# A change to a kernel

A Trainium2 kernel in raw Bass. Each change is traced through the code before it is run; then its result is given, and at the end why.

## The inputs

From the reference program:

~~~python
kernel_name = 'mk_flamingo_gated_d1_seqx_r2_65f1e9'
~~~

The reference program's inputs, by name, type and shape:

~~~text
x: float32 [8, 512, 512]
ctx_1024: float32 [8, 512, 512]
g_xattn: float32 [1]
g_ffn: float32 [1]
L0_xattn_w_igate: float32 [4, 1536]
L0_xattn_b_igate: float32 [4]
L0_xattn_w_fgate: float32 [4, 1536]
L0_xattn_b_fgate: float32 [4]
L0_xattn_ln_weight: float32 [512]
L0_ffn_Wg: float32 [8, 512]
L0_ffn_W1: float32 [8, 512, 2048]
L0_ffn_b1: float32 [8, 2048]
L0_ffn_W2: float32 [8, 2048, 512]
L0_ffn_b2: float32 [8, 512]
~~~

## The kernel

This version passes the check below. Parts that the changes do not touch are left out, as marked.

~~~python
from contextlib import ExitStack
import concourse.bass as bass
from concourse import mybir
# ... lines 4 to 9 stand in the diff
P = 128
B, S, D = 8, 512, 512
NH = 4
DH = D // NH
ST = S // P
KT = D // P
E = 8
HID = 2048
HT = HID // P
TOK = B * S
TT = TOK // P
TOPK = 2
CAP = int(round(TOPK * TOK * 1.05 / E))
HI = -(-CAP // P)
RT = 2 * -(-CAP // (2 * HI))
CT = 3
NC = HI // CT
CW = CT * RT
assert HI == CT * NC and CW <= 512 and CAP <= HI * RT
PAD = P
NQ = TOPK * TT
LN_EPS = 1e-5
NORM_EPS = 1e-6
SCORE_SCALE = float(DH) ** -0.5
# ... lines 34 to 42 stand in the diff
    def __init__(self, engine, signal, turn=0, per_turn=0):
        self.engine, self.sem, self.turn, self.per_turn, self.n = engine, signal, turn, per_turn, 0
    def __call__(self, ins):
        self.n += 1
        ins.then_inc(self.sem, 1)
        self.engine.wait_ge(self.sem, self.turn * self.per_turn + self.n)
    def closed(self):
        assert self.n == self.per_turn, (self.sem, self.n)
def build(nc, x, ctx_in, g_xattn, g_ffn, w_ig, b_ig, w_fg, b_fg, ln_w, w_router, w1, b1, w2, b2, out):
# ... lines 52 to 57 stand in the diff
    stack = ExitStack()
    with stack:
        def sb(name, shape, dt=F32, where=stack):
            return where.enter_context(nc.sbuf_tensor(name, shape, dt))
        def sem(name):
            return stack.enter_context(nc.semaphore(name))
        PS = stack.enter_context(nc.psum_tensor("PS", [P, 8, 512], F32))
# ... lines 65 to 91 stand in the diff
        tanh_x = sb("tanh_x", [P, 1], F32, a_mem)
        wrouter = sb("wrouter", [P, KT, QUAD], F32, a_mem)
# ... lines 94 to 125 left out
        x_hi = sb("x_hi", [P, NC, KT, CW], F32R)
# ... lines 127 to 133 left out
        weight_now = sb("weight_now", [P, HI])
        rows_add = [sb(f"rows_add{t}", [P, 1], I32) for t in range(CT)]
        rows_turn = sb("rows_turn", [P, HI], I32)
# ... lines 137 to 141 left out
        pool_const = sem("pool_const")
# ... lines 143 to 145 left out
        v_setup = sem("v_setup")
# ... lines 147 to 153 left out
        front_copied = sem("front_copied")
# ... lines 155 to 178 left out
        head_copied = sem("head_copied")
# ... lines 180 to 188 left out
        logits_copied = sem("logits_copied")
# ... lines 190 to 192 left out
        b_chain = sem("b_chain")
        b_sub = sem("b_sub")
# ... lines 195 to 202 stand in the diff
        raw_in = [sem(f"raw_in{i}") for i in range(2)]
        w_upper = sem("w_upper")
        w_ready = sem("w_ready")
        row_in = [sem(f"row_in{i}") for i in range(3)]
        rows_turned = sem("rows_turned")
        x_upper = sem("x_upper")
# ... lines 209 to 215 left out
        y_ready = sem("y_ready")
# ... lines 217 to 221 left out
        weight_copied = sem("weight_copied")
        V, A, G, T = nc.vector, nc.scalar, nc.gpsimd, nc.tensor
# ... lines 224 to 235 left out
        READ = [-3, -1, -1, 0]
# ... lines 237 to 242 left out
            return b[0] * (2 * each) + (b[1] * each + more)
        def at_own(b, each, more):
# ... lines 245 to 259 stand in the diff
        STEPS = NC * HT
        TURN_AT = {c * HT + 7 + 2 * t: CT * c + t for c in range(NC) for t in range(CT)}
        AHEAD = 2
        def turns_of(n, last):
# ... lines 264 to 272 left out
        def wait_past(eng, signal, value):
            if not isinstance(value, int) or value > 0:
                eng.wait_ge(signal, value)
        def wait_apart(eng, signal, value):
            if isinstance(value, int):
                return wait_past(eng, signal, value)
            eng.wait_ge(signal, value)
            eng.sem_inc(passed, 1)
        def wait_step(eng, e, n):
            c, j = divmod(n, HT)
            if j == HT - 1:
                eng.wait_ge(y_tile, e * HI + CT * (c + 1))
            else:
                eng.wait_ge(y_step, e * (NC * (HT - 1)) + (c * (HT - 1) + j + 1))
# ... lines 287 to 294 left out
        def _(sp):
# ... lines 296 to 308 left out
            def store_maxima(b):
                wait_apart(sp, max_made, at(b, 1, 1))
                sp.dma_start(maxima_dram[number(b)].rearrange("(h s) -> h s", h=NH), g_max[:, :]).then_inc(max_out, 16)
# ... lines 312 to 317 left out
            def store_x1(b):
                p = b[1] % 2
                wait_apart(sp, x1_made, START + at(b, 1, 1))
                sp.dma_start(out_rows[number(b)], x_back[p][:, :, :]).then_inc(x1_stored[p], 16)
            def store_xn(b):
                wait_apart(sp, xn_made, START + at(b, 1, 1))
                sp.dma_start(xn_rows[number(b)], xn[:, :, :]).then_inc(xn_stored, 16)
            def slot(b):
                ahead, front, back, last = near(b, 2), near(b, 1), near(b, -1), near(b, -2)
# ... lines 327 to 334 left out
            sp.wait_ge(pool_const, 1)
            sp.dma_start(wload[0:NH, :], w_fg).then_inc(const_in, 16)
            sp.dma_start(wload[NH:GR, :], w_ig).then_inc(const_in, 16)
            sp.dma_start(gate_bias[:, 0:NH], b_fg.partition_broadcast(P)).then_inc(const_in, 16)
            sp.dma_start(gate_bias[:, NH:GR], b_ig.partition_broadcast(P)).then_inc(const_in, 16)
            sp.dma_start(rload[:, :], w_router).then_inc(const_in, 16)
            sp.dma_start(bload[:, :], b1.rearrange("e (j p) -> (e j) p", p=P)).then_inc(const_in, 16)
            sp.dma_start(tanh_x[:, :], g_xattn.partition_broadcast(P)).then_inc(const_in, 16)
            sp.dma_start(tanh_f[:, :], g_ffn.partition_broadcast(P)).then_inc(const_in, 16)
# ... lines 344 to 349 stand in the diff
                slot((i, 2))
                slot((i, 3))
            for b in range(B - 2, B):
# ... lines 353 to 363 left out
            for g in range(HT // 2):
                if g == HT // 4:
# ... lines 366 to 371 stand in the diff
            with sp.Fori(0, E - 1) as e:
                load_b2(e)
# ... lines 374 to 376 left out
            sp.wait_ge(y_added, 16 * HI * E)
            for p in range(2):
# ... lines 379 to 384 stand in the diff
            for s in from_start:
                pool.sem_inc(s, START)
            G.memset(zeros[:, :], 0.0).then_inc(pool_const, 1)
            G.memset(ones[:, :], 1.0).then_inc(pool_const, 1)
            pool.wait_ge(pool_const, 2)
            G.affine_select(out=ident[:, :], in_=ones[:, 0:P], compare_op=ALU.is_equal, fill=0.0, base=0,
                            pattern=[[-1, P]], channel_multiplier=1).then_inc(pool_const, 1)
            G.memset(wgate[:, :, :], 0.0)
            G.memset(wrouter[:, :, :], 0.0)
            for p in range(2):
                G.memset(vs[p][:, :, :, DH:VW], 1.0)
            G.affine_select(out=upper[:, :], in_=ones[:, 0:P], compare_op=ALU.is_gt, fill=0.0, base=0,
# ... lines 397 to 407 stand in the diff
            def mask(b, h):
                wait_apart(pool, decay_made, at(b, 4, h + 1))
                diag = decay[h % 2][:, :, :].rearrange("p t s -> p (t s)")
                diag = bass.AP(diag.tensor, diag.offset, [list(diag.ap[0]), [S + P, ST], [1, P]])
                G.affine_select(out=diag, in_=diag, compare_op=ALU.is_ge, fill=0.0, base=0,
                                pattern=[[0, ST], [1, P]], channel_multiplier=-1).then_inc(decay_masked, 1)
# ... lines 414 to 424 left out
            def first_rests(tiles):
                for j in tiles:
                    pool.wait_ge(w_upper, j + 1)
                    G.tensor_tensor(w_lo[:, w_at(j), 0:D].rearrange("p (k c) -> p k c", k=KT), raw_w1(j),
                                    w_hi[:, w_at(j), 0:D].bitcast(F32).rearrange("p (k c) -> p k c", k=KT), ALU.subtract)
# ... lines 430 to 440 stand in the diff
            pool.wait_ge(pad_stored, 16)
            pool.wait_ge(const_in, 16 * N_CONST)
            def gather(rows, ring, free):
                if free is not None:
                    wait_apart(pool, rows_turned, free)
                G.indirect_dma_start(out=gathered[0:RT, ring, :], out_offset=None, in_=xn_dram[:, :],
                                     in_offset=bass.IndirectOffsetOnAxis(ap=rows[0:RT, :], axis=0)
                                     ).then_inc(row_in[ring], 16)
            def add_rows(e, u, ordered=True):
                wait_apart(pool, y_ready, START + e * HI + (u + 1))
                if u > 0 and ordered:
                    wait_apart(pool, y_added, e * (16 * HI) + 16 * u)
# ... lines 453 to 462 stand in the diff
                G.tensor_copy(rows_turn[:, 0:turns], slot_row[:, bass.ds(e * HI + CT, turns)]).then_inc(turn_rows_copied, 1)
                wait_apart(pool, turn_rows_copied, e + 1)
                for c in range(NC):
# ... lines 466 to 476 stand in the diff
        def _(pe):
            pe.wait_ge(const_in, 16 * N_CONST)
            pe.wait_ge(pool_const, 4)
            for k in range(3 * KT):
                T.transpose(PS[:, SCORE, k * GR:(k + 1) * GR], wload[:, k * P:(k + 1) * P], ident[0:GR, 0:GR])
            for k in range(KT):
                T.transpose(PS[:, SCORE + 1, k * E:(k + 1) * E], rload[:, k * P:(k + 1) * P], ident[0:E, 0:E])
            T.transpose(PS[:, SCORE + 2, 0:P], bload[:, :], ident[:, :]).then_inc(weights_turned, 1)
            def turn_front(b, pos):
# ... lines 486 to 490 left out
                wait_past(pe, front_copied, at(b, 8, pos - 1))
                if pos == 1 and b[1] >= 3:
                    pe.wait_ge(logits_copied, START + at(b, 1, -3))
                for k in range(KT):
                    rows = qn[:, t, k * P:(k + 1) * P] if pos < ST else vs[p][:, t, k, 0:DH]
                    ins = T.transpose(PS[:, TURN + pos % 2, k * P:(k + 1) * P], rows, ident[:, :])
                ins.then_inc(front_turned, 1)
            def gate_products(b):
                p = b[1] % 2
                pe.wait_ge(front_copied, at(b, 8, 8))
                wait_past(pe, top_made, at(b, 1, 0))
                if b[1] >= 2:
                    pe.wait_ge(back_copied, START + at(b, 4, -8))
# ... lines 504 to 530 left out
            def scores(b, h):
                p = b[1] % 2
                for place, t in enumerate(SCORE_ORDER):
                    wait_past(pe, scored, at(b, 16, 4 * h + READ[place]))
                    T.matmul(score_ps[t], kT[p][:, h, t * P:(t + 1) * P], qT[p][:, h, t * P:S],
                             start=True, stop=True).then_inc(scores_made, 1)
            def outputs(b, h):
                p = b[1] % 2
                wait_past(pe, head_copied, at(b, 4, h))
# ... lines 540 to 547 left out
            def turn_back(b, t, spread):
                pe.wait_ge(xn_made, START + at(b, 1, 1))
                if t == 0:
                    pe.wait_ge(top_made, columns_before(b, 3))
                if t == 0 or not spread:
                    pe.wait_ge(back_copied, START + at(b, 4, t))
# ... lines 554 to 556 left out
            def router_products(b):
                pe.wait_ge(back_copied, START + at(b, 4, 4))
                pe.wait_ge(front_copied, min(b[1] + 4, B) * 8 if isinstance(b[0], int) else at(b, 8, 32))
                pe.wait_ge(logits_copied, START + at(b, 1, 0))
                for k in range(KT):
                    ins = T.matmul(PS[k * QUAD:(k + 1) * QUAD, TURN + 1, :], wrouter[:, k, :], xnT[:, k, :], start=True, stop=True)
                ins.then_inc(router_summed, 1)
            def turn_logits(b):
                wait_apart(pe, router_copied, at(b, 1, 1))
# ... lines 566 to 571 stand in the diff
                when(b, scores, 0)
                when(front, turn_front, 3)
                when(last, turn_back, 0, spread)
                when(front, turn_front, 4)
                when(front, turn_front, 5)
                when(last, turn_back, 1, spread)
                when(front, turn_front, 6)
                when(front, turn_front, 7)
# ... lines 580 to 595 stand in the diff
                when(front, turn_maxima)
# ... lines 597 to 602 left out
            with pe.Fori(0, (B - 4) // 2) as i:
                slot((i, 2))
# ... lines 605 to 620 stand in the diff
                    wait_apart(pe, x_ready, copied)
# ... lines 622 to 628 stand in the diff
                c, j = n // HT % NC, n % HT
                if j == 0:
                    pe.wait_ge(x_ready, e * HI + CT * (n // HT + 1))
                if n // HT % NC == 0:
# ... lines 633 to 640 left out
            def expert(e, last):
                def second_layer(n):
                    c, j = divmod(n, HT)
                    pe.wait_ge(h_split, e * STEPS + (n + 1))
                    for t in range(CT):
                        if j == 0:
                            pe.wait_ge(y_taken, START + e * HI + (CT * (c - 1) + t + 1))
                        for a, (h, w) in enumerate(((h_hi, w_hi), (h_hi, w_lo), (h_lo, w_hi))):
                            ins = T.matmul(PS[0:RT, YB + t, :], h[:, n % 3, t * RT:(t + 1) * RT], w[:, w_at(j), D:2 * D],
                                           start=(j == 0 and a == 0), stop=(j == HT - 1 and a == 2))
                        if j == HT - 1:
                            ins.then_inc(y_tile, 1)
                    if j < HT - 1:
                        ins.then_inc(y_step, 1)
                for n in range(STEPS):
                    if n + AHEAD < STEPS or not last:
                        first_layer(e, n + AHEAD)
                    for m in turns_of(n, last):
                        turn_rows(m % CT, (m + 1) % 2, e * (16 * NC) + 16 * (m // CT + 2), e * HI + (m + 2))
                    second_layer(n)
# ... lines 661 to 666 left out
        def _(act):
# ... lines 668 to 720 left out
            def slot(b, chain):
                ahead, front, back, last = near(b, 2), near(b, 1), near(b, -1), near(b, -2)
# ... lines 723 to 762 left out
            A.activation(tanh_f[:, :], tanh_f[:, :], ACT.Tanh).then_inc(tanh_made, 1)
# ... lines 764 to 775 left out
            def upper_x(c, t, bank, turned):
                act.wait_ge(rows_turned, turned)
                A.copy(x_hi[:, c, :, t * RT:(t + 1) * RT],
                       PS[:, XB + bank, :].rearrange("p (k c) -> p k c", k=KT)[:, :, 0:RT]).then_inc(x_upper, 1)
            def upper_w(j, raw_arrived, free=None):
# ... lines 781 to 786 left out
                A.copy(w_hi[:, w_at(j), D:2 * D], raw_w2(j)).then_inc(w_upper, 1)
            def first_w(tiles):
                for j in tiles:
                    upper_w(j, 32 * (j // 4 + 1))
            act.wait_ge(head_summed, NH * B)
# ... lines 792 to 797 left out
            first_w(EARLY[:4])
# ... lines 799 to 817 stand in the diff
                if n % STEPS == 0:
                    if n > 0:
                        act.wait_ge(h_upper, e * STEPS + n)
                    A.copy(b1_now[:, :], b1_all[:, bass.ds(e * HT + n // STEPS * HT, HT)]).then_inc(b1_copied, 1)
# ... lines 822 to 824 left out
                    act.wait_ge(h_split, e * STEPS + (n - 2))
# ... lines 826 to 836 stand in the diff
                        next_w(n - (STEPS - HT + 3))
                if not last:
# ... lines 839 to 845 stand in the diff
        def _(dve):
            link = Chain(dve, v_setup)
            V_SLOT = 23
            def newton(kind, b, n, chain):
                v, y, w = (small[kind][:, k, 0:n] for k in (2, 3, 4))
                dve.wait_ge(seed_made[kind], at(b, 1, 1))
# ... lines 852 to 854 left out
            def row_stats(kind, src, chain):
# ... lines 856 to 858 left out
                dve.sem_inc(passed, 1)
# ... lines 860 to 863 left out
                V.tensor_scalar(small[kind][:, 2, 0:ST], small[kind][:, 1, 0:ST], LN_EPS, None, ALU.add).then_inc(var_made[kind], 1)
# ... lines 865 to 875 left out
            def gates_first(b, chain):
# ... lines 877 to 880 left out
                V.scalar_tensor_tensor(g_t[:, :, :], f, -1.0, f, ALU.mult, ALU.max).then_inc(abs_made, 1)
# ... lines 882 to 915 left out
            def back_stats(b, chain):
# ... lines 917 to 933 left out
                V.tensor_scalar(head_plane(2), head_plane(7), LN_EPS, None, ALU.add).then_inc(var_made[1], 1)
            def back_norm(b, chain):
                newton(1, b, NHT, chain)
                chain(V.tensor_tensor(head_plane(9), head_plane(3), head_plane(5), ALU.mult))
                V.scalar_tensor_tensor(head_plane(8), head_plane(6), -1.0, head_plane(9), ALU.mult, ALU.mult).then_inc(scales_made, 1)
            def residual(b, half, chain):
# ... lines 940 to 946 left out
                for t in tiles:
                    mine = x_back[b[1] % 2][:, t, :].rearrange("p (h c) -> p h c", h=NH)
# ... lines 949 to 951 left out
            def second_stats(b, chain):
                dve.wait_ge(x1_made, START + at(b, 1, 1))
                row_stats(2, x_back[b[1] % 2], chain)
            def second_norm(b, chain):
                newton(2, b, ST, chain)
                dve.wait_ge(back_turned, START + at(b, 4, 0))
# ... lines 958 to 961 left out
            def copy_logits(b):
# ... lines 963 to 976 stand in the diff
                when(b, head_stats, 0)
# ... lines 978 to 982 left out
                when(b, weigh, 3)
# ... lines 984 to 994 stand in the diff
            link(V.tensor_copy(wrouter[:, :, 0:E], PS[:, SCORE + 1, 0:KT * E].rearrange("p (k e) -> p k e", e=E)))
            link(V.tensor_reduce(fold[:, :], ident[:, :].rearrange("p (q g) -> p g q", q=P // QUAD)[:, 0:GR, :], AX.X, ALU.add))
            link(V.tensor_copy(b1_all[:, :], PS[:, SCORE + 2, 0:P]))
            dve.wait_ge(tanh_made, 1)
            link(V.tensor_scalar(gvec[:, :], gvec[:, :], 1.0, tanh_x[:, 0:1], ALU.add, ALU.mult))
            dve.sem_inc(consts_ready, 1)
# ... lines 1001 to 1008 left out
            for b in range(B - 2, B):
                slot((0, b), link)
# ... lines 1011 to 1075 stand in the diff
                                w_hi[:, w_at(j), 0:D].bitcast(F32).rearrange("p (k c) -> p k c", k=KT), ALU.subtract)
                V.tensor_tensor(w_lo[:, w_at(j), D:2 * D], raw_w2(j), w_hi[:, w_at(j), D:2 * D].bitcast(F32), ALU.subtract)\
                    .then_inc(w_ready, 1)
            def rest_of_x(c, t, bank, count):
                dve.wait_ge(x_upper, count)
                V.tensor_tensor(x_lo[:, c, :, t * RT:(t + 1) * RT], PS[:, XB + bank, :].rearrange("p (k c) -> p k c", k=KT)[:, :, 0:RT],
                                x_hi[:, c, :, t * RT:(t + 1) * RT].bitcast(F32), ALU.subtract).then_inc(x_ready, 1)
            for p in range(2):
                dve.wait_ge(x1_stored[p], START + 16 * (B // 2))
            dve.wait_ge(pad_stored, 16)
            dve.wait_ge(xn_stored, 16 * (B + 1))
            for t in range(CT):
                rest_of_x(0, t, t % 2, t + 1)
            def split_hidden(e, n):
                dve.wait_ge(h_upper, e * STEPS + (n + 1))
# ... lines 1091 to 1099 stand in the diff
                        dve.wait_ge(y_tile, e * HI + (u + 1))
                        if u == 0:
                            dve.wait_ge(b2_in, e * 16 + 16)
                        if c == 0:
                            dve.wait_ge(rows_free, START + e)
                        else:
# ... lines 1106 to 1111 stand in the diff
                        dve.wait_ge(y_taken, START + e * HI + (u + 1))
                        V.tensor_scalar(y_out[0:RT, t, :], y_out[0:RT, t, :], weight_now[0:RT, u:u + 1], None,
                                        ALU.mult).then_inc(y_ready, 1)
                def next_w(j):
                    rest_of_w(j, e * HT + (HT + j + 1))
                for n in range(AHEAD, STEPS if last else STEPS + AHEAD):
                    split_hidden(e, n)
                    for m in turns_of(n - AHEAD, last):
                        rest_of_x(*x_place(m), (m + 1) % 2, e * HI + (CT + m + 1))
                    if n > HT and n % HT == AHEAD - 1:
                        take(n // HT - 1)
                    if not last and n >= STEPS - HT + 3:
                        next_w(n - (STEPS - HT + 3))
                    if n > HT and n % HT == AHEAD - 1:
                        weigh_rows(n // HT - 1)
                    if n > STEPS:
                        next_w(HT - 1)
                if last:
                    take(NC - 1)
                    weigh_rows(NC - 1)
# ... lines 1132 to 1153 left out
~~~

## The check

Each version is built for the chip and then run in the instruction-level simulator with its race detector on. The run must end, and the outputs must be finite and agree with the reference within bounds. A version can fail by a data race, a semaphore race, a deadlock, NaN or inf, wrong values, a read of memory that it has not written, or a refusal by the build. The simulator fills memory that was never written with NaN and refuses most reads of bytes that still belong to an earlier tile.

## Change 1, to the kernel above

~~~diff
--- before.py
+++ after.py
@@ -4,6 +4,7 @@
 F32 = mybir.dt.float32
 F32R = mybir.dt.float32r
 I32 = mybir.dt.int32
+BF16 = mybir.dt.bfloat16
 ALU = mybir.AluOpType
 ACT = mybir.ActivationFunctionType
 AX = mybir.AxisListType
@@ -34,9 +35,10 @@
 VW = DH + 2
 GR = 2 * NH
 QUAD = 32
-DROPPED = 1000.0
+DROPPED = 1000.0 * RT
 LOWEST = -3.0e38
-QG = 8
+RING = 8
+GROUPS = ((0, 4), (4, 7), (7, 8))
 ROUND = 1.5 * 2 ** 23
 START = 3
 class Chain:
@@ -52,6 +54,7 @@
     x_rows = x.rearrange("b (t p) d -> b p t d", p=P)
     ctx_rows = ctx_in.rearrange("b (t p) (h c) -> b t p h c", p=P, h=NH)
     xn_dram = nc.dram_tensor("xn_rows", (TOK + PAD, D), F32, kind="Internal").ap()
+    prob_dram = nc.dram_tensor("prob_rows", (TOK + PAD, E), F32, kind="Internal").ap()
     maxima_dram = nc.dram_tensor("maxima_rows", (B, NH * S), F32, kind="Internal").ap()
     out_rows = out[0:TOK, :].rearrange("(b t p) d -> b p t d", b=B, p=P)
     xn_rows = xn_dram[0:TOK, :].rearrange("(b t p) d -> b p t d", b=B, p=P)
@@ -65,27 +68,29 @@
         ident = sb("ident", [P, P])
         b1_all = sb("b1_all", [P, E * HT])
         slot_row = sb("slot_row", [P, E * HI], I32)
-        slot_weight = sb("slot_weight", [P, E * HI])
+        logits = sb("logits", [P, TT, E])
+        soft = sb("soft", [P, 2, TT])
+        tanh_f = sb("tanh_f", [P, 1])
+        slot_prob = sb("slot_prob", [P, NC, CT, E])
         a_mem = ExitStack()
         ones = sb("ones", [P, S], F32, a_mem)
-        logits = sb("logits", [P, TT, E], F32, a_mem)
-        tanh_f = sb("tanh_f", [P, 1], F32, a_mem)
-        iota_e = sb("iota_e", [P, NQ, E], F32, a_mem)
+        iota_e = sb("iota_e", [P, E], F32, a_mem)
         iota_p = sb("iota_p", [P, P], F32, a_mem)
         token = sb("token", [P, NQ], F32, a_mem)
+        slot_at = sb("slot_at", [P, E * HI], F32, a_mem)
         upper = sb("upper", [P, P], F32, a_mem)
+        upper_b = sb("upper_b", [P, P], BF16, a_mem)
+        ones_b = sb("ones_b", [P, P], BF16, a_mem)
         pad_row = sb("pad_row", [P, 1], F32, a_mem)
-        prob = sb("prob", [P, TT, E], F32, a_mem)
-        work = sb("work", [P, NQ, E], F32, a_mem)
-        chosen = sb("chosen", [P, NQ, E], F32, a_mem)
-        base = sb("base", [P, NQ, E], F32, a_mem)
+        work = sb("work", [P, 2, TT // 2, E], F32, a_mem)
+        chosen = sb("chosen", [P, TT, TOPK, E], BF16, a_mem)
+        picked = sb("picked", [P, TT // 2, TOPK, E], F32, a_mem)
+        carry = sb("carry", [P, TOPK * E], F32, a_mem)
         rb = sb("rb", [P, 8, NQ], F32, a_mem)
-        row_f = sb("row_f", [P, E * HI], F32, a_mem)
-        b_mem = a_mem.enter_context(ExitStack())
-        one_lo = sb("one_lo", [P, 2, QG, P], F32, b_mem)
-        one_hi = sb("one_hi", [P, 2, QG, E * HI], F32, b_mem)
-        hi_vals = sb("hi_vals", [P, 2, QG, 2, E * HI], F32, b_mem)
-        b_mem.close()
+        second = sb("second", [P, E * HI], F32, a_mem)
+        filled = sb("filled", [P, E * HI], F32, a_mem)
+        one_lo = sb("one_lo", [P, RING, P], F32, a_mem)
+        one_hi = sb("one_hi", [P, RING, E * HI], F32, a_mem)
         zeros = sb("zeros", [P, D], F32, a_mem)
         gate_bias = sb("gate_bias", [P, GR], F32, a_mem)
         not_after = sb("not_after", [P, P], F32, a_mem)
@@ -195,8 +200,10 @@
         b_exp = sem("b_exp")
         choice_made = sem("choice_made")
         ranks_made = sem("ranks_made")
-        one_hi_made = sem("one_hi_made")
-        rows_spread = sem("rows_spread")
+        carry_made = sem("carry_made")
+        prob_made = sem("prob_made")
+        prob_stored = sem("prob_stored")
+        prob_in = [sem(f"prob_in{c}") for c in range(NC)]
         onehot_made = sem("onehot_made")
         onehot_used = sem("onehot_used")
         table_made = sem("table_made")
@@ -245,15 +252,15 @@
             return b[0] * each + (b[1] // 2 * each + more)
         def number(b):
             return b[0] * 2 + b[1]
-        EARLY, MIDDLE = range(0, HT // 2), range(HT // 2, HT - 4)
-        LATE = range(HT - 4, HT)
+        EARLY, SOON, LATER = range(0, 6), range(6, 10), range(10, HT)
         LAST_BATCH = (0, B - 1)
-        def one_hot(out, width, which):
-            return nc.vector.tensor_tensor(out, iota_p[:, 0:width].rearrange("p (o c) -> p o c", o=1).to_broadcast([P, QG, width]),
-                                           which.rearrange("p (q o) -> p q o", o=1).to_broadcast([P, QG, width]), ALU.is_equal)
-        def times_value(ops, g, a):
-            value = rb[:, 6 + a, g * QG:(g + 1) * QG].rearrange("p (q o) -> p q o", o=1).to_broadcast([P, QG, E * HI])
-            return ops.tensor_tensor(hi_vals[:, g % 2, :, a, :], one_hi[:, g % 2, :, :], value, ALU.mult)
+        TABLE, RANKS = 0, (0, 6, 7)
+        SECOND = E * HI
+        def rank_ps(g):
+            n = (GROUPS[g][1] - GROUPS[g][0]) * ST
+            return PS[:, RANKS[g], 0:(n + 1) * TOPK * E].rearrange("p (t c) -> p t c", c=TOPK * E)
+        def in_slot(b, n):
+            return isinstance(b[0], int) and b[1] == n
         def there(b):
             return not isinstance(b[0], int) or 0 <= b[1] < B
         YB, HB, XB = 0, 3, 6
@@ -344,6 +351,7 @@
             sp.dma_start(gvec[:, :], ln_w.partition_broadcast(P)).then_inc(const_in, 16)
             sp.dma_start(xn_dram[TOK:TOK + PAD, :], zeros[:, :]).then_inc(xn_stored, 16)
             sp.dma_start(out[TOK:TOK + PAD, :], zeros[:, :]).then_inc(pad_stored, 16)
+            sp.dma_start(prob_dram[TOK:TOK + PAD, :], zeros[:, 0:E]).then_inc(prob_stored, 16)
             for b in range(-1, 2):
                 slot((0, b))
             with sp.Fori(0, (B - 4) // 2) as i:
@@ -366,6 +374,9 @@
                     store_x1(LAST_BATCH)
                     store_xn(LAST_BATCH)
                 load_weights(0, g, None if g < 2 else 2 * (g - 1))
+                if g == 5:
+                    sp.wait_ge(prob_made, 1)
+                    sp.dma_start(prob_dram[0:TOK, :].rearrange("(t p) e -> p t e", p=P), logits[:, :, :]).then_inc(prob_stored, 16)
             def load_b2(e):
                 wait_apart(sp, y_taken, START + e * HI)
                 sp.dma_start(b2_row[:, :], b2[e].partition_broadcast(P)).then_inc(b2_in, 16)
@@ -379,6 +390,7 @@
                 sp.wait_ge(x1_stored[p], START + 16 * (B // 2))
             sp.wait_ge(pad_stored, 16)
             sp.wait_ge(xn_stored, 16 * (B + 1))
+            sp.wait_ge(prob_stored, 32)
             sp.wait_ge(const_in, 16 * N_CONST)
         @block.gpsimd
         def _(pool):
@@ -397,11 +409,13 @@
                             pattern=[[1, P]], channel_multiplier=-1)
             G.affine_select(out=not_after[:, :], in_=ones[:, 0:P], compare_op=ALU.is_ge, fill=0.0, base=0,
                             pattern=[[1, P]], channel_multiplier=-1)
-            G.iota(iota_e[:, :, :], pattern=[[0, NQ], [-1, E]], base=E, channel_multiplier=0,
+            G.iota(iota_e[:, :], pattern=[[-1, E]], base=E, channel_multiplier=0,
+                   allow_small_or_imprecise_dtypes=True)
+            G.iota(slot_at[:, :].rearrange("p (e h) -> p e h", e=E), pattern=[[0, E], [RT, HI]], base=0, channel_multiplier=1,
                    allow_small_or_imprecise_dtypes=True)
             G.iota(iota_p[:, :], pattern=[[1, P]], base=0, channel_multiplier=0,
                    allow_small_or_imprecise_dtypes=True)
-            G.iota(token[:, :].rearrange("p (k t) -> p k t", k=TOPK), pattern=[[0, TOPK], [P, TT]], base=-TOK,
+            G.iota(token[:, :].rearrange("p (t k) -> p t k", k=TOPK), pattern=[[P, TT], [0, TOPK]], base=-TOK,
                    channel_multiplier=1, allow_small_or_imprecise_dtypes=True)
             G.iota(pad_row[:, :], pattern=[[0, 1]], base=TOK, channel_multiplier=1,
                    allow_small_or_imprecise_dtypes=True).then_inc(pool_const, 1)
@@ -430,11 +444,7 @@
                     G.tensor_tensor(w_lo[:, w_at(j), D:2 * D], raw_w2(j), w_hi[:, w_at(j), D:2 * D].bitcast(F32), ALU.subtract)\
                         .then_inc(w_ready, 1)
             first_rests(EARLY)
-            first_rests(MIDDLE)
-            for g in range(NQ // QG):
-                pool.wait_ge(one_hi_made, g + 1)
-                times_value(G, g, 0).then_inc(rows_spread, 1)
-            pool.wait_ge(table_made, 2)
+            pool.wait_ge(table_made, 1)
             pool.wait_ge(xn_stored, 16 * (B + 1))
             for p in range(2):
                 pool.wait_ge(x1_stored[p], START + 16 * (B // 2))
@@ -453,10 +463,14 @@
                 G.indirect_dma_start(out=out[:, :], out_offset=bass.IndirectOffsetOnAxis(ap=rows_add[u % CT][0:RT, :], axis=0),
                                      in_=y_out[0:RT, u % CT, :], in_offset=None, compute_op=ALU.add,
                                      bounds_check=TOK + PAD - 1, oob_is_err=True).then_inc(y_added, 16)
+            def gather_prob(rows, c, t):
+                G.indirect_dma_start(out=slot_prob[0:RT, c, t, :], out_offset=None, in_=prob_dram[:, :],
+                                     in_offset=bass.IndirectOffsetOnAxis(ap=rows[0:RT, :], axis=0)
+                                     ).then_inc(prob_in[c], 16)
             for t in range(CT):
                 gather(slot_row[:, t:t + 1], t, None)
-            first_rests(LATE)
-            def expert(e, last):
+            first_rests(SOON)
+            def expert(e, last, first=False):
                 turns = HI - CT if last else HI
                 for ring in range(CT):
                     wait_apart(pool, row_in[ring], e * (16 * NC) + 16)
@@ -466,11 +480,19 @@
                     if c < NC - 1 or not last:
                         for m in range(CT * c, CT * c + CT):
                             gather(rows_turn[:, m:m + 1], m % CT, e * HI + (m + 1))
+                        if first and c == 0:
+                            first_rests(LATER)
+                            pool.wait_ge(prob_stored, 32)
+                            for t in range(CT):
+                                gather_prob(slot_row[:, t:t + 1], 0, t)
+                        for m in range(CT * c, CT * c + CT):
+                            gather_prob(rows_turn[:, m:m + 1], (c + 1) % NC, m % CT)
                     for t in range(CT):
                         add_rows(e, CT * c + t, ordered=not (last and c == NC - 1 and t > 0))
                 wait_apart(pool, y_added, e * (16 * HI) + 16 * HI)
                 pool.sem_inc(rows_free, 1)
-            with pool.Fori(0, E - 1) as e:
+            expert(0, False, first=True)
+            with pool.Fori(1, E - 1) as e:
                 expert(e, False)
             expert(E - 1, True)
         @block.tensor
@@ -566,6 +588,30 @@
                 for t in range(ST):
                     ins = T.matmul(logit_ps[:, t, :], logit_rows[:, t * P:(t + 1) * P], fold[:, :], start=True, stop=True)
                 ins.then_inc(logits_made, 1)
+            def ranks(g):
+                t0, n = GROUPS[g][0] * ST, (GROUPS[g][1] - GROUPS[g][0]) * ST
+                pe.wait_ge(choice_made, g + 1)
+                pe.wait_ge(front_copied, 8 * B)
+                if g > 0:
+                    pe.wait_ge(head_copied, NH * B)
+                pe.wait_ge(carry_made, g + 1)
+                before = carry[:, :].rearrange("p (o c) -> p o c", o=1).to_broadcast([P, n + 1, TOPK * E])
+                T.matmul(rank_ps(g), ident[:, :], before, start=True, stop=False)
+                picks = chosen[:, :, :, :].rearrange("p t k e -> p t (k e)")
+                T.matmul(rank_ps(g)[:, 0:n, :], upper_b[:, :], picks[:, t0:t0 + n, :], start=False, stop=False)
+                for t in range(n):
+                    above = picks[:, t0 + t:t0 + t + 1, :].to_broadcast([P, n - t, TOPK * E])
+                    ins = T.matmul(rank_ps(g)[:, t + 1:n + 1, :], ones_b[:, :], above, start=False, stop=(t == n - 1))
+                ins.then_inc(ranks_made, 1)
+            def tables(q0, q1):
+                if q0 == 0:
+                    pe.wait_ge(onehot_made, 1)
+                    T.matmul(PS[:, TABLE, 0:2 * SECOND], ident[:, :], zeros[:, 0:2 * SECOND], start=True, stop=False)
+                for q in range(q0, q1):
+                    k = q % TOPK
+                    pe.wait_ge(onehot_made, q + 1)
+                    T.matmul(PS[:, TABLE, k * SECOND:(k + 1) * SECOND], one_lo[:, q % RING, :], one_hi[:, q % RING, :],
+                             start=False, stop=(q == NQ - 1)).then_inc(onehot_used, 1)
             def slot(b):
                 ahead, front, last = near(b, 2), near(b, 1), near(b, -2)
                 spread = not there(b)
@@ -580,16 +626,26 @@
                 when(last, turn_back, 2, spread)
                 when(b, outputs, 0)
                 when(last, turn_back, 3, spread)
+                if in_slot(b, B):
+                    tables(16, 28)
+                if in_slot(b, B + 1):
+                    ranks(1)
                 when(b, scores, 1)
                 when(front, gate_products)
                 when(b, outputs, 1)
+                if in_slot(b, B - 1):
+                    tables(0, 8)
                 when(front, fold_gates)
                 when(last, router_products)
+                if in_slot(b, B - 2):
+                    ranks(0)
                 when(b, scores, 2)
                 when(front, gate_sums)
                 when(ahead, turn_front, 0)
                 when(front, turn_gates)
                 when(b, outputs, 2)
+                if in_slot(b, B - 1):
+                    tables(8, 16)
                 when(b, scores, 3)
                 when(last, turn_logits)
                 when(b, outputs, 3)
@@ -605,16 +661,9 @@
                 slot((i, 3))
             for b in range(B - 2, B + 2):
                 slot((0, b))
-            pe.wait_ge(choice_made, 1)
-            flat = chosen[:, :, :].rearrange("p q e -> p (q e)")
-            T.matmul(PS[:, 0, :], upper[:, :], flat, start=True, stop=True)
-            T.matmul(PS[:, 1, :], ones[:, 0:P], flat, start=True, stop=True).then_inc(ranks_made, 1)
-            for q in range(NQ):
-                if q % QG == 0:
-                    pe.wait_ge(onehot_made, q // QG + 1)
-                    pe.wait_ge(rows_spread, q // QG + 1)
-                T.matmul(PS[:, 2, 0:2 * E * HI], one_lo[:, q // QG % 2, q % QG, :], hi_vals[:, q // QG % 2, q % QG, :, :].rearrange("p a h -> p (a h)"),
-                         start=(q == 0), stop=(q == NQ - 1)).then_inc(onehot_used, 1)
+            tables(28, 56)
+            ranks(2)
+            tables(56, NQ)
             def turn_rows(t, bank, landed, copied):
                 wait_apart(pe, row_in[t], landed)
                 if copied is not None:
@@ -622,7 +671,7 @@
                 for k in range(KT):
                     ins = T.transpose(PS[:, XB + bank, k * P:k * P + RT], gathered[0:RT, t, k * P:(k + 1) * P], ident[0:RT, 0:RT])
                 ins.then_inc(rows_turned, 1)
-            pe.wait_ge(table_made, 2)
+            pe.wait_ge(table_made, 1)
             for t in range(CT):
                 turn_rows(t, t % 2, 16, None if t < 2 else t - 1)
             def first_layer(e, n):
@@ -799,19 +848,17 @@
             seed(2, LAST_BATCH, fixed)
             for t in range(ST):
                 copy_back(LAST_BATCH, t, True)
-            first_w(EARLY[4:6])
+            first_w(EARLY[4:])
             copy_router(LAST_BATCH)
-            act.wait_ge(b_sub, 1)
-            A.activation(prob[:, :, :], prob[:, :, :], ACT.Exp).then_inc(b_exp, 1)
-            first_w(EARLY[6:])
+            first_w(SOON[:2])
             for p in range(2):
                 act.wait_ge(x1_stored[p], START + 16 * (B // 2))
             act.wait_ge(pad_stored, 16)
             act.wait_ge(xn_stored, 16 * (B + 1))
-            act.wait_ge(logits_copied, START + B)
-            first_w(MIDDLE)
-            first_w(LATE)
-            act.wait_ge(table_made, 2)
+            first_w(SOON[2:])
+            act.wait_ge(b_sub, 1)
+            A.activation(logits[:, :, :], logits[:, :, :], ACT.Exp).then_inc(b_exp, 1)
+            act.wait_ge(table_made, 1)
             for t in range(CT):
                 upper_x(0, t, t % 2, t + 1)
             def hidden(e, n):
@@ -826,11 +873,13 @@
                 A.activation(h_raw[:, n % 3, :], PS[:, HB + n % 3, 0:CW], ACT.Gelu, bias=b1_now[:, n % HT:n % HT + 1])
                 A.activation(h_hi[:, n % 3, :], PS[:, HB + n % 3, 0:CW], ACT.Gelu,
                              bias=b1_now[:, n % HT:n % HT + 1]).then_inc(h_upper, 1)
-            def expert(e, last):
+            def expert(e, last, first=False):
                 def next_w(j):
                     upper_w(j, e * 128 + (128 + 32 * (j // 4 + 1)), (e, STEPS - HT + j))
                 for n in range(AHEAD, STEPS if last else STEPS + AHEAD):
                     hidden(e, n)
+                    if first and n - AHEAD < len(LATER):
+                        first_w(LATER[n - AHEAD:n - AHEAD + 1])
                     for m in turns_of(n - AHEAD, last):
                         upper_x(*x_place(m), (m + 1) % 2, e * HI + (CT + m + 1))
                     if not last and n >= STEPS - HT + 3:
@@ -839,7 +888,8 @@
                     next_w(HT - 1)
             for n in range(AHEAD):
                 hidden(0, n)
-            with act.Fori(0, E - 1) as e:
+            expert(0, False, first=True)
+            with act.Fori(1, E - 1) as e:
                 expert(e, False)
             expert(E - 1, True)
         @block.vector
@@ -963,14 +1013,68 @@
                 dve.wait_ge(logits_made, START + at(b, 1, 1))
                 V.tensor_copy(logits[:, bass.ds(b[0] * 8 + 4 * b[1], ST), :] if not isinstance(b[0], int)
                               else logits[:, 4 * b[1]:4 * b[1] + ST, :], logit_ps).then_inc(logits_copied, 1)
+            def over_e(v, n):
+                return v.rearrange("p (q o) -> p q o", o=1).to_broadcast([P, n, E])
+            def select(g, chain):
+                t0, n = GROUPS[g][0] * ST, (GROUPS[g][1] - GROUPS[g][0]) * ST
+                dve.wait_ge(logits_copied, START + GROUPS[g][1])
+                by_rank = rb[:, :, :].rearrange("p a (t k) -> p a t k", k=TOPK)
+                first = iota_e[:, :].rearrange("p (o e) -> p o e", o=1).to_broadcast([P, n, E])
+                mine, rest = work[:, 0, 0:n, :], work[:, 1, 0:n, :]
+                for k in range(TOPK):
+                    top, place = by_rank[:, 0, t0:t0 + n, k], by_rank[:, 1, t0:t0 + n, k]
+                    left = logits[:, t0:t0 + n, :] if k == 0 else rest
+                    chain(V.tensor_reduce(top, left, AX.X, ALU.max))
+                    chain(V.tensor_tensor(mine, left, over_e(top, n), ALU.is_equal))
+                    chain(V.tensor_tensor(mine, mine, first, ALU.mult))
+                    chain(V.tensor_reduce(place, mine, AX.X, ALU.max))
+                    chain(V.tensor_tensor(chosen[:, t0:t0 + n, k, :], first, over_e(place, n), ALU.is_equal))
+                    if k == 0:
+                        chain(V.scalar_tensor_tensor(rest, chosen[:, t0:t0 + n, 0, :], LOWEST, left, ALU.mult, ALU.add))
+                dve.sem_inc(choice_made, 1)
+                q0, q1 = TOPK * t0, TOPK * (t0 + n)
+                V.tensor_scalar(rb[:, 2, q0:q1], rb[:, 1, q0:q1], -float(HI), float(E * HI), ALU.mult, ALU.add)
+            def slots(g, chain):
+                t0, n = GROUPS[g][0] * ST, (GROUPS[g][1] - GROUPS[g][0]) * ST
+                q0, q1 = TOPK * t0, TOPK * (t0 + n)
+                at_q = [rb[:, a, q0:q1] for a in range(8)]
+                seconds = rb[:, 3, :].rearrange("p (t k) -> p t k", k=TOPK)[:, t0:t0 + n, 1]
+                dve.wait_ge(ranks_made, g + 1)
+                V.tensor_copy(carry[:, :], rank_ps(g)[:, n, :]).then_inc(carry_made, 1)
+                chain(V.tensor_tensor(picked[:, 0:n, :, :].rearrange("p t k e -> p t (k e)"), rank_ps(g)[:, 0:n, :],
+                                      chosen[:, t0:t0 + n, :, :].rearrange("p t k e -> p t (k e)"), ALU.mult))
+                chain(V.tensor_reduce(at_q[3], picked[:, 0:n, :, :].rearrange("p t k e -> p (t k) e"), AX.X, ALU.add))
+                chain(V.tensor_scalar(at_q[4], at_q[3], float(CAP), DROPPED, ALU.is_ge, ALU.mult))
+                chain(V.tensor_tensor(at_q[3], at_q[3], at_q[4], ALU.add))
+                chain(V.tensor_scalar(seconds, seconds, -1.0, float(CAP - 1), ALU.mult, ALU.add))
+                chain(V.tensor_scalar(at_q[4], at_q[3], 1.0 / RT, 0.5 / RT - 0.5, ALU.mult, ALU.add))
+                chain(V.tensor_scalar(at_q[4], at_q[4], ROUND, None, ALU.add))
+                chain(V.tensor_scalar(at_q[4], at_q[4], -ROUND, None, ALU.add))
+                chain(V.scalar_tensor_tensor(at_q[5], at_q[4], -float(RT), at_q[3], ALU.mult, ALU.add))
+                V.tensor_tensor(at_q[4], at_q[4], at_q[2], ALU.add)
+                chain(V.tensor_tensor(at_q[6], token[:, q0:q1], at_q[5], ALU.subtract))
+            def onehots(q0, q1):
+                for q in range(q0, q1):
+                    if q >= RING:
+                        dve.wait_ge(onehot_used, q - RING + 1)
+                    V.tensor_scalar(one_hi[:, q % RING, :], iota_p[:, 0:E * HI], rb[:, 4, q:q + 1], rb[:, 6, q:q + 1],
+                                    ALU.is_equal, ALU.mult)
+                    V.tensor_scalar(one_lo[:, q % RING, :], iota_p[:, :], rb[:, 5, q:q + 1], None,
+                                    ALU.is_equal).then_inc(onehot_made, 1)
             def slot(b, chain):
                 ahead, front, back, last = near(b, 2), near(b, 1), near(b, -1), near(b, -2)
                 when(back, head_stats, LAST_STATS)
                 when(b, weigh, 0)
                 when(back, back_stats, chain)
                 when(ahead, front_stats, chain)
+                if in_slot(b, B - 2):
+                    select(0, chain)
+                if in_slot(b, B - 1):
+                    onehots(0, 8)
                 when(back, back_norm, chain)
                 when(b, weigh, 1)
+                if in_slot(b, B - 1):
+                    onehots(8, 16)
                 when(ahead, front_norm, chain)
                 when(back, residual, 0, chain)
                 when(front, gates_first, chain)
@@ -984,11 +1088,17 @@
                 when(back, second_stats, chain)
                 when(last, copy_logits)
                 when(front, gate_tops)
+                if in_slot(b, B - 2):
+                    slots(0, chain)
                 when(b, head_stats, 2)
                 when(b, head_stats, 3)
                 when(back, second_norm, chain)
             slot((0, -2), link)
             dve.wait_ge(weights_turned, 1)
+            dve.wait_ge(pool_const, 4)
+            link(V.tensor_copy(upper_b[:, :], upper[:, :]))
+            link(V.tensor_copy(ones_b[:, :], ones[:, 0:P]))
+            V.memset(carry[:, :], 0.0).then_inc(carry_made, 1)
             wt = PS[:, SCORE, 0:3 * KT * GR].rearrange("p (k g) -> p k g", g=GR)
             link(V.tensor_copy(wgate[:, :, 0:GR], wt[:, 0:2 * KT, :]))
             link(V.tensor_tensor(wgate[:, KT:2 * KT, 0:GR], wgate[:, KT:2 * KT, 0:GR], wt[:, 2 * KT:3 * KT, :], ALU.add))
@@ -1011,65 +1121,36 @@
             head_stats(LAST_BATCH, LAST_STATS)
             back_stats(LAST_BATCH, link)
             back_norm(LAST_BATCH, link)
+            onehots(16, 28)
             residual(LAST_BATCH, 0, link)
             residual(LAST_BATCH, 1, link)
             copy_logits(near(LAST_BATCH, -1))
             second_stats(LAST_BATCH, link)
             second_norm(LAST_BATCH, link)
+            select(1, link)
+            onehots(28, 32)
+            slots(1, link)
+            onehots(32, 56)
             copy_logits(LAST_BATCH)
-            link = Chain(dve, b_chain)
-            top = rb[:, 0, :]
-            dve.wait_ge(logits_copied, START + B)
-            def over_e(v, n):
-                return v.rearrange("p (q o) -> p q o", o=1).to_broadcast([P, n, E])
-            link(V.tensor_reduce(rb[:, 1, 0:TT], logits[:, :, :], AX.X, ALU.max))
-            V.tensor_tensor(prob[:, :, :], logits[:, :, :], over_e(rb[:, 1, 0:TT], TT), ALU.subtract).then_inc(b_sub, 1)
+            select(2, link)
+            slots(2, link)
+            taken = carry[:, 0:E].rearrange("p (e o) -> p e o", o=1).to_broadcast([P, E, HI])
+            dve.wait_ge(carry_made, 4)
+            V.tensor_tensor(filled[:, :].rearrange("p (e h) -> p e h", e=E), slot_at[:, :].rearrange("p (e h) -> p e h", e=E),
+                            taken, ALU.is_ge)
+            onehots(56, NQ)
+            dve.wait_ge(onehot_used, NQ)
+            link(V.tensor_tensor(second[:, :], PS[:, TABLE, SECOND:2 * SECOND], filled[:, :], ALU.mult))
+            link(V.scalar_tensor_tensor(second[:, :], second[:, :], pad_row[:, 0:1], PS[:, TABLE, 0:SECOND], ALU.add, ALU.add))
+            V.tensor_copy(slot_row[:, :], second[:, :]).then_inc(table_made, 1)
+            dve.wait_ge(table_made, 1)
+            link(V.tensor_reduce(soft[:, 0, :], logits[:, :, :], AX.X, ALU.max))
+            V.tensor_tensor(logits[:, :, :], logits[:, :, :], over_e(soft[:, 0, :], TT), ALU.subtract).then_inc(b_sub, 1)
             dve.wait_ge(b_exp, 1)
-            link(V.tensor_reduce(rb[:, 1, 0:TT], prob[:, :, :], AX.X, ALU.add))
-            link(V.reciprocal(rb[:, 1, 0:TT], rb[:, 1, 0:TT]))
-            link(V.tensor_tensor(prob[:, :, :], prob[:, :, :], over_e(rb[:, 1, 0:TT], TT), ALU.mult))
-            for k in range(TOPK):
-                q0, q1 = k * TT, (k + 1) * TT
-                first = iota_e[:, q0:q1, :]
-                link(V.tensor_reduce(top[:, q0:q1], prob[:, :, :], AX.X, ALU.max))
-                link(V.tensor_tensor(work[:, q0:q1, :], prob[:, :, :], over_e(top[:, q0:q1], TT), ALU.is_equal))
-                link(V.tensor_tensor(work[:, q0:q1, :], work[:, q0:q1, :], first, ALU.mult))
-                link(V.tensor_reduce(rb[:, 2, q0:q1], work[:, q0:q1, :], AX.X, ALU.max))
-                link(V.tensor_tensor(chosen[:, q0:q1, :], first, over_e(rb[:, 2, q0:q1], TT), ALU.is_equal))
-                if k == 0:
-                    link(V.scalar_tensor_tensor(prob[:, :, :], chosen[:, q0:q1, :], -2.0, prob[:, :, :], ALU.mult, ALU.add))
-            dve.sem_inc(choice_made, 1)
-            dve.wait_ge(ranks_made, 1)
-            link(V.tensor_copy(work[:, :, :], PS[:, 1, :].rearrange("p (q e) -> p q e", e=E)))
-            for ex in range(E):
-                ins = V.tensor_tensor_scan(base[:, :, ex], ones[:, 0:NQ], work[:, :, ex], 0.0, ALU.mult, ALU.add)
-            link(ins)
-            link(V.tensor_tensor(base[:, :, :], base[:, :, :], work[:, :, :], ALU.subtract))
-            link(V.tensor_tensor(base[:, :, :], base[:, :, :], PS[:, 0, :].rearrange("p (q e) -> p q e", e=E), ALU.add))
-            link(V.tensor_tensor(base[:, :, :], base[:, :, :], chosen[:, :, :], ALU.mult))
-            link(V.tensor_reduce(rb[:, 3, :], base[:, :, :], AX.X, ALU.add))
-            link(V.tensor_scalar(rb[:, 4, :], rb[:, 3, :], 1.0 / RT, 0.5 / RT - 0.5, ALU.mult, ALU.add))
-            link(V.tensor_scalar(rb[:, 4, :], rb[:, 4, :], ROUND, None, ALU.add))
-            link(V.tensor_scalar(rb[:, 4, :], rb[:, 4, :], -ROUND, None, ALU.add))
-            link(V.scalar_tensor_tensor(rb[:, 5, :], rb[:, 4, :], -float(RT), rb[:, 3, :], ALU.mult, ALU.add))
-            link(V.tensor_scalar(rb[:, 2, :], rb[:, 2, :], -float(HI), float(E * HI), ALU.mult, ALU.add))
-            link(V.tensor_tensor(rb[:, 4, :], rb[:, 4, :], rb[:, 2, :], ALU.add))
-            link(V.tensor_scalar(rb[:, 3, :], rb[:, 3, :], float(CAP), DROPPED, ALU.is_ge, ALU.mult))
-            link(V.tensor_tensor(rb[:, 4, :], rb[:, 4, :], rb[:, 3, :], ALU.add))
-            V.tensor_tensor(rb[:, 6, :], token[:, :], rb[:, 5, :], ALU.subtract)
-            link(V.tensor_scalar(rb[:, 7, :], top, tanh_f[:, 0:1], None, ALU.mult))
-            for g in range(NQ // QG):
-                if g >= 2:
-                    dve.wait_ge(onehot_used, (g - 1) * QG)
-                one_hot(one_hi[:, g % 2, :, :], E * HI, rb[:, 4, g * QG:(g + 1) * QG]).then_inc(one_hi_made, 1)
-                one_hot(one_lo[:, g % 2, :, :], P, rb[:, 5, g * QG:(g + 1) * QG])
-                dve.wait_ge(one_hi_made, g + 1)
-                times_value(V, g, 1).then_inc(onehot_made, 1)
-            dve.wait_ge(onehot_used, NQ)
-            link(V.tensor_scalar(row_f[:, :], PS[:, 2, 0:E * HI], pad_row[:, 0:1], None, ALU.add))
-            V.tensor_copy(slot_row[:, :], row_f[:, :]).then_inc(table_made, 1)
-            V.tensor_copy(slot_weight[:, :], PS[:, 2, E * HI:2 * E * HI]).then_inc(table_made, 1)
-            dve.wait_ge(table_made, 2)
+            link(V.tensor_reduce(soft[:, 0, :], logits[:, :, :], AX.X, ALU.add))
+            link(V.reciprocal(soft[:, 1, :], soft[:, 0, :]))
+            V.scalar_tensor_tensor(logits[:, :, :], logits[:, :, :], tanh_f[:, 0:1], over_e(soft[:, 1, :], TT),
+                                   ALU.mult, ALU.mult).then_inc(prob_made, 1)
             def rest_of_w(j, count):
                 dve.wait_ge(w_upper, count)
                 V.tensor_tensor(w_lo[:, w_at(j), 0:D].rearrange("p (k c) -> p k c", k=KT), raw_w1(j),
@@ -1091,9 +1172,6 @@
                 V.tensor_tensor(h_lo[:, n % 3, :], h_raw[:, n % 3, :], h_hi[:, n % 3, :].bitcast(F32), ALU.subtract)\
                     .then_inc(h_split, 1)
             def expert(e, last):
-                dve.wait_ge(y_ready, START + e * HI)
-                V.tensor_copy(weight_now[:, :], slot_weight[:, bass.ds(e * HI, HI)]).then_inc(weight_copied, 1)
-                dve.wait_ge(weight_copied, e + 1)
                 def take(c):
                     for t in range(CT):
                         u = CT * c + t
@@ -1106,6 +1184,10 @@
                             dve.wait_ge(y_added, e * (16 * HI) + 16 * (u - CT + 1))
                         V.tensor_tensor(y_out[0:RT, t, :], PS[0:RT, YB + t, :], b2_row[0:RT, :], ALU.add).then_inc(y_taken, 1)
                 def weigh_rows(c):
+                    dve.wait_ge(prob_in[c], e * (16 * CT) + 16 * CT)
+                    V.tensor_copy(weight_now[0:RT, CT * c:CT * c + CT], slot_prob[0:RT, c, :, bass.ds(e, 1)].rearrange("p t o -> p (t o)"))\
+                        .then_inc(weight_copied, 1)
+                    dve.wait_ge(weight_copied, e * NC + (c + 1))
                     for t in range(CT):
                         u = CT * c + t
                         V.tensor_copy(rows_add[t][:, :], slot_row[:, bass.ds(e * HI + u, 1)])
~~~

### Trace

1. Hunks in order.
 - Constants: adds BF16; DROPPED = 120000; RING = 8; GROUPS.
 - Memory: prob_dram; logits, soft, tanh_f and slot_prob become permanent; the phase-A arrays are resized and b_mem goes.
 - Semaphores: carry_made, prob_made, prob_stored, prob_in[3].
 - Helpers: EARLY/SOON/LATER; TABLE bank 0; RANKS banks 0, 6, 7.
 - SP: pad and probability stores.
 - Pool: iotas, prob gathers, expert 0 peeled.
 - PE: ranks and tables spread over the slots.
 - ACT: weight order, Exp on logits, expert 0 peeled.
 - DVE: select, slots, onehots, table merge, softmax after the table, weights from slot_prob.

2. Shapes. CAP = 1075, HI = 9, RT = 120, E*HI = 72, TT = 32, NQ = 64. Group 0 has n = 16, so `rank_ps` takes 17*16 = 272 fp32 columns, within one bank. TABLE uses 144. `slot_prob` is 3*3*8*4 = 288 B. Permanent growth is about 1.3 KB. The arrays before `zeros` go from 15912 to about 16324 B. The full space total cannot be formed.

3. Does the rank matmul count correctly? The group starts with ident times carry (start=True), adds `upper_b` over n tiles, then `ones_b` of tile t into t+1..n. Column n thus ends as carry plus all picks. For t = 15 the target is column block 16 alone. Values 0/1 are exact in bf16, and sums go to fp32 PSUM. The operands are bf16 with bf16, or fp32 with fp32. Only the first matmul clears bits, and it covers every column. Correct.

4. Are second choices dropped as before? Formerly the rank was n1 + r2, kept below CAP. Now the slot is CAP-1-r2, masked by `slot_at >= taken`, which is n1 + r2 <= CAP-1. Same condition, with slots disjoint from first choices. For r2 >= CAP the quotient is near -1000, which matches no iota column; first choices land near +1000. The lo part stays in 0..119. The table value token-lo plus pad_row gives the token, and an empty slot gives a pad row, whose probability row is zero. Values hold.

5. Carry counts: memset 1, slots(0) 2, slots(1) 3, slots(2) 4. `pe.wait_ge(carry_made, g + 1)` asks 1, 2, 3, and each overwrite follows `ranks_made, g + 1`. Both sides of carry are ordered.

6. logits_copied: select(0) in slot 6 asks START+4, batches 0..3, copied by slot 5. select(1) asks START+7 after copy of batch 6, and select(2) START+8 after the last. Choice indices q 0..31, 32..55, 56..63 match onehots ranges.

7. Ring hang? onehots(16,28) last needs onehot_used 20, and PE has passed 16 and consumes 16..27 in slot B. onehots(28,32) needs 24 at most. slots(1) needs ranks(1), in slot B+1 after tables(16,28). onehots(32,56) first needs 25, already met; q = 55 needs 48, reached by tables(28,56). ranks(2) follows 56. The last eight need 56. No cycle.

8. Bank 0: ranks(0) result is read by slots(0) before onehot_made 1, on which `tables` waits before its clearing matmul. The map of the other phase-A banks is left out, so nothing is claimed for it.

9. Weight loading. SP's g = 4 needs w_ready 6 (EARLY). g = 5 needs 8, from SOON after table_made. SP then waits prob_made, which needs only ACT tiles 8 and 9, loaded at g = 4. g = 7 needs w_ready 12; Pool's LATER waits w_upper 11.., given by ACT at n = 2, 3. Pool issues the first row gathers before LATER, so turns at n = 7 can run. This progresses. ACT no longer waits `logits_copied, START + B`, and tiles 6 and 7 no longer follow b_sub; what w_hi overlays is left out.

10. Softmax: tanh_f, logits and soft are permanent. b_sub, b_exp, prob_made and `sp.wait_ge(prob_made, 1)` order DVE, ACT and the store. Gathers wait prob_stored 32, both stores. The two pointer scalars in one_hi share fp32, and no DVE op has two PSUM tensors. These operands are legal.

11. slot_prob writes against reads. prob_in[c] gets 48 per expert, and DVE waits `e * (16 * CT) + 16 * CT`, all three landed. Chunk 0 for e+1 is gathered at c = 2 of e, after y_ready of chunks 0 and 1; DVE's read precedes these. Chunks 1 and 2 are likewise behind y_ready. slot_prob is ordered.

12. What of the index operand, rows_turn? At c = 2 of expert 0, `gather_prob(rows_turn[:, m:m + 1], (c + 1) % NC, m % CT)` runs with m = 6, 7, 8 and signals prob_in[0]. Expert 1 then starts with waits on `row_in[ring]`, 64 for each ring, followed by `G.tensor_copy(rows_turn[:, 0:turns], ...)`. That overwrites columns 6..8. The row_in waits cover the row gathers only. The three new gathers signal prob_in[0], whose first waiter for value 96 is DVE's weigh_rows(0) in expert 1, later than the copy.

13. Could another wait close it? Indices m = 0..5 are closed: DVE waits prob_in[1] and prob_in[2] before the y_ready values Pool awaits. For m = 6..8, y_ready of chunk 2 depends on prob_in[2], not on new prob_in[0] counts. Pool does wait y_added in full, from DMAs issued later on the same queue. The Trainium skill's DMA page says placing DMAs on one queue or engine does not order them and names the completion semaphore as the ordering an author has, though it grants that a later descriptor's completion implies earlier reads finished. On silicon the Q7 cores read the indices while generating descriptors, so the y_added wait makes a real misread unlikely. A detector that holds the index read until the DMA's own increment finds no edge. The pre-existing row_in loop before this copy protects just such reads, and has no prob_in counterpart.

14. Expert 0's chunk 0 reads slot_row, never rewritten, so that part is clean. The exposure recurs in each of experts 1..7.

15. Weighing: arithmetic, counts and progress hold on the printed lines. The one open place is the overwrite of rows_turn against the last three probability gathers, unordered by their own semaphore. The forecast is a data race, with doubt over how the index read is accounted and over the hidden overlays.

Verdict before the run: it fails with a data race (chance of passing: 45 in 100).

### Result

The version passed the check. It also gave the right result on a Trainium2 chip.

## Why change 1 passed

A near version failed with a data race:

~~~text
RaceCondition: Single-core race (core 0)
WRITE(x_hi) without proper synchronization with prior op READ(tanh_f) which is DVE instruction #1002, but this WRITE is only synchronized with DVE instructions through #999.
[cut]
~~~

From that version to this one:

~~~diff
--- before.py
+++ after.py
@@ -71,8 +71,8 @@
         logits = sb("logits", [P, TT, E])
         soft = sb("soft", [P, 2, TT])
+        tanh_f = sb("tanh_f", [P, 1])
         slot_prob = sb("slot_prob", [P, NC, CT, E])
         a_mem = ExitStack()
         ones = sb("ones", [P, S], F32, a_mem)
-        tanh_f = sb("tanh_f", [P, 1], F32, a_mem)
         iota_e = sb("iota_e", [P, E], F32, a_mem)
         iota_p = sb("iota_p", [P, P], F32, a_mem)
~~~

The riskiest move puts the softmax after the slot table. DVE increments `table_made`, then still runs `V.scalar_tensor_tensor(logits[:, :, :], logits[:, :, :], tanh_f[:, 0:1], ...)`. ACT waits `b_sub` for its Exp, waits `table_made, 1`, and then starts `upper_x`, writing `x_hi`. Nothing there waits for `prob_made`. So everything the late softmax touches must lie outside the phase-A bytes that `x_hi` reuses.

The line that keeps this right is `tanh_f = sb("tanh_f", [P, 1])`, with `logits` and `soft`, allocated before `a_mem = ExitStack()`. The near version had `tanh_f` in `a_mem`. Its message names exactly that pair: WRITE(x_hi) against READ(tanh_f) by DVE #1002, with synchronization only through #999. If waits carry no number, #999 is likely the subtract that increments `b_sub`; reduce, reciprocal and the read are the next three.

In the kernel before the change `tanh_f` also sat in `a_mem`, but its DVE read (`rb[:, 7, :]`) came before `table_made`, for which ACT waited.

The deciding rule comes from the code and the message: a buffer read after the release signal must not share bytes with what that signal lets another engine write.

The trace in hindsight. The forecast was wrong. Steps 12 and 13 took the last three `gather_prob(rows_turn[:, m:m + 1], (c + 1) % NC, m % CT)` calls for a race, assuming without support that only their own `prob_in` increment counts. Before the copy into `rows_turn`, Pool runs `wait_apart(pool, y_added, e * (16 * HI) + 16 * HI)`, and the add DMAs of chunk 2 are issued after those gathers. The Trainium skill's DMA page says that on SWDGE all 16 engines post the increment, and that it is a strongly ordered write landing only after every earlier write from that engine. The full `y_added` count therefore implies that the gathers landed and their indices were used. Step 13 cited the part about unordered data and the rule on finished reads, and saw the full `y_added` wait, but missed this. Step 14 was also wrong about expert 7: there `turns` is `HI - CT`, so the copy rewrites columns 0..5 only and leaves columns 6..8 alone.

Step 10 noted "tanh_f, logits and soft are permanent" but tested no reuse. It never set the reads after `table_made` beside ACT's `upper_x`. The printed `a_mem` list and the order of the ACT waits showed that place.

To carry over. When a computation moves past the signal that lets other engines reuse a memory phase, check that each buffer it still reads or writes is allocated outside that phase. Before calling a DMA unordered, check whether the full count of a later DMA of the same queue, on the same engines, covers it.
